# A change to a kernel

A Trainium2 kernel in raw Bass. Each change is traced through the code before it is run; then its result is given, and at the end why.

## The inputs

From the reference program:

~~~python
kernel_name = 'mk_gps_d1_gnn_r32_85af66'
~~~

The reference program's inputs, by name, type and shape:

~~~text
x: float32 [3125, 256]
src: int32 [50000]
dst: int32 [50000]
L0_gnn_W1: float32 [256, 128]
L0_gnn_b1: float32 [128]
L0_gnn_W2: float32 [128, 256]
L0_gnn_b2: float32 [256]
L0_mix_t: float32 [4]
L0_mix_w_qkv: float32 [256, 384]
L0_mix_mem_kv: float32 [2, 4, 32, 4]
L0_mix_w_out: float32 [128, 256]
L0_mix_b_out: float32 [256]
L0_mix_g_out: float32 [256]
L0_mix_g_pre: float32 [256]
L0_ffn_router_w: float32 [8, 256]
L0_ffn_w1: float32 [8, 256, 256]
L0_ffn_b1: float32 [8, 256]
L0_ffn_w2: float32 [8, 256, 256]
L0_ffn_b2: float32 [8, 256]
~~~

## The kernel

This version passes the check below. Parts that the changes do not touch are left out, as marked.

~~~python
from contextlib import ExitStack
import concourse.bass as bass
from concourse import mybir
ALU = mybir.AluOpType
ACT = mybir.ActivationFunctionType
AX = mybir.AxisListType
F32 = mybir.dt.float32
BF16 = mybir.dt.bfloat16
F16 = mybir.dt.float16
F32R = mybir.dt.float32r
I32 = mybir.dt.int32
P = 128
NODES, DIM, HID, EDGES = 3125, 256, 128, 50000
HEADS, HEAD_DIM, MEM = 4, 32, 4
EXPERTS = 8
W = 5
PT = 125
C = 5
SLOTS = C * W
# ... lines 20 to 24 left out
CH = STEPS // P
KEYS = SLOTS * W
NO_NODE = 4000
NO_KEY = 1000.0
UNIT = 8
# ... lines 30 to 48 stand in the diff
    def __init__(self, eng, sem):
        self.eng, self.sem, self.n, self.base = eng, sem, 0, 0
    def did(self, ins):
        ins.then_inc(self.sem, 1)
        self.n += 1
    def wait(self):
        self.eng.wait_ge(self.sem, self.base + self.n)
# ... lines 56 to 60 left out
def gps_layer(nc, x, src, dst, gnn_w1, gnn_b1, gnn_w2, gnn_b2, w_qkv, mem_kv, w_out, b_out, g_out,
              g_pre, router_w, moe_w1, moe_b1, moe_w2, moe_b2, out):
    ctx = ExitStack()
    with ctx:
        def sb(name, shape, dt, scope=ctx):
            return scope.enter_context(nc.sbuf_tensor(name, shape, dt))
        def sem(name):
            return ctx.enter_context(nc.semaphore(name))
        psA, psB, psC, psD = (ctx.enter_context(nc.psum_tensor(f"ps{n}", [P, 1024], F32)) for n in "ABCD")
        ident = sb("ident", [P, P], F32)
        ident_row = sb("ident_row", [P, P], F32)
# ... lines 72 to 87 left out
        stats = sb("stats", [P, SLOTS, 6], F32)
        mv = sb("mv", [P, SLOTS, 2], F32)
        rstd = sb("rstd", [P, SLOTS], F32)
        small = sb("small", [P, 4, SLOTS], F32)
# ... lines 92 to 98 stand in the diff
        HOT_BYTES = 2 * UNIT * 2 * P * 2
        HS2_BYTES = SLOTS * 2 * HID * 2
        COUNTS_AT = SUMS_BYTES + HS2_BYTES + HOT_BYTES + 2 * 2 * HID * 4
        with ExitStack() as st:
            used = 0
            def early(name, shape, dt):
                nonlocal used
                size = {F32: 4, I32: 4, F16: 2, BF16: 2}[dt]
                for n in shape[1:]:
                    size *= n
                used += size
                return sb(name, shape, dt, st)
# ... lines 111 to 123 left out
            prev_w = early("prev_w", [P, TCH], I32)
            w_of_s = early("w_of_s", [P, CH], F32)
# ... lines 126 to 132 stand in the diff
            wcat = early("wcat", [P, 2, HID + QKV], F32)
# ... lines 134 to 142 left out
            qred = early("qred", [P, SLOTS * HEADS], F32)
            ctx_sb = early("ctx_sb", [P, P + 1], F32)
            ctx_m = early("ctx_m", [P, P], F32)
# ... lines 146 to 152 stand in the diff
            up_to(SUMS_BYTES, "hs2")
# ... lines 154 to 176 left out
        with ExitStack() as st:
# ... lines 178 to 181 left out
            hs2 = sb("hs2", [P, SLOTS, 2, HID], F16, st)
            hot = sb("hot", [P, 2, UNIT // PAIR, 2, P, PAIR], BF16, st)
            sum_both = sb("sum_both", [P, 2, 2 * HID], F32, st)
# ... lines 185 to 198 stand in the diff
            member = sb("member", [P, W, EXPERTS], BF16, st)
# ... lines 200 to 208 left out
            pick = sb("pick", [P, 2, W, EXPERTS], F32, st)
            picked = sb("picked", [P, 2, W, EXPERTS], F32, st)
            place_of = sb("place_of", [P, W, EXPERTS], F32, st)
            place_f = sb("place_f", [P, 2, W], F32, st)
            place = sb("place", [P, 2, SLOTS], I32, st)
# ... lines 214 to 220 left out
            past_n = sb("past_n", [1, MOE_TILES, EXPERTS], F32, st)
            tile_e = sb("tile_e", [1, MOE_TILES], F32, st)
            tile_n = sb("tile_n", [1, MOE_TILES], F32, st)
# ... lines 224 to 238 stand in the diff
            g_sb = sb("g_sb", [P, 2, 2, SLOT], F32, st)
            h_hi = sb("h_hi", [P, 2, 2, SLOT], F32R, st)
            h_lo = sb("h_lo", [P, 2, 2, SLOT], F32R, st)
            y = sb("y", [P, 3, 2, DIM], F32, st)
        pads = sem("pads")
# ... lines 244 to 247 left out
        in_w1, in_w2 = sem("in_w1"), sem("in_w2")
        vector_done = sem("vector_done")
# ... lines 250 to 288 left out
        acc_mixed = sem("acc_mixed")
# ... lines 290 to 293 left out
        summed = sem("summed")
# ... lines 295 to 298 left out
        tok_ok = sem("tok_ok")
# ... lines 300 to 302 left out
        w_hi_ok = sem("w_hi_ok")
        w_lo_ok = sem("w_lo_ok")
# ... lines 305 to 313 left out
        members_ok = sem("members_ok")
        weights_in_row = sem("weights_in_row")
        rank_in = sem("rank_in")
        place_ok = sem("place_ok")
        total_in = sem("total_in")
        table_ok = sem("table_ok")
        spread = sem("spread")
        tok_transposed = sem("tok_transposed")
        slots_in = [sem(f"slots_in{b}") for b in range(X_BUFS)]
# ... lines 323 to 338 stand in the diff
        hs_high_ok = sem("hs_high_ok")
# ... lines 340 to 345 left out
        second_sums_ok = sem("second_sums_ok")
# ... lines 347 to 353 stand in the diff
        TOKEN_PARTS = ((0, 0, W, psA[:, 0:W * P]), (1, 0, 3, psA[:, W * P:8 * P]), (1, 3, W, psC[:, DIM:2 * DIM]))
        LOGITS, RANKS, TOTAL = psC[0:PT, 512:512 + W * EXPERTS], psC[0:PT, 576:576 + W * EXPERTS], psC[0:1, 640:640 + EXPERTS]
# ... lines 356 to 359 left out
        acc_v = acc[:, :, :].rearrange("p (c m) f -> p c (m f)", m=W)
# ... lines 361 to 366 left out
        def sum_place(k, g):
            return sum_both[:, (SG * k + g) % 2, 0:HID * len(SUM_GROUPS[g])]
        @block.sync
        def _(sp):
# ... lines 371 to 377 stand in the diff
                sp.dma_start(e_sb[n_last:n_last + 1, TCH - 1, 0:tail], e[(full + n_last) * P:EDGES].rearrange("(p e) -> p e", p=1)).then_inc(in_edges, 16)
            ends = dst[0:(EDGES // P) * P].rearrange("(t e) -> t e", e=P)[:, P - 1:P]
            sp.dma_start(prev_dst[1:P, 0:1], ends[0:P - 1, :], allow_slow_non_contiguous=True).then_inc(in_edges, 16)
# ... lines 381 to 384 left out
            for lo, hi in ((0, 112), (112, PT)):
                sp.dma_start(acc_v[lo:hi], x_v[lo:hi]).then_inc(in_x, 16)
            loads = [
# ... lines 388 to 394 left out
                (b2_all[:, :], gnn_b2.rearrange("(a f) -> a f", a=1).to_broadcast([P, DIM])),
                (bout_all[:, :], b_out.rearrange("(a f) -> a f", a=1).to_broadcast([P, DIM])),
                (gout_all[:, :], g_out.rearrange("(a f) -> a f", a=1).to_broadcast([P, DIM])),
# ... lines 398 to 419 stand in the diff
                sp.wait_ge(kept_ok[k], 16)
# ... lines 421 to 465 stand in the diff
            pool.iota(iota_s[:, :], [[1, STEPS]], base=0, channel_multiplier=0, **kw).then_inc(consts, 1)
            pool.iota(t_of16[:, :], [[P, TCH]], base=0, channel_multiplier=1, **kw).then_inc(consts, 1)
            pool.iota(s_of[:, :], [[P, CH]], base=0, channel_multiplier=1, **kw).then_inc(consts, 1)
            pool.iota(ident_row[:, :], [[1, P]], base=0, channel_multiplier=0, **kw).then_inc(consts, 1)
            pool.iota(ident_col[:, :], [[0, 1]], base=0, channel_multiplier=1, **kw).then_inc(consts, 1)
            pool.iota(iota_j[:, :, :], [[1, P], [0, PAIR]], base=0, channel_multiplier=0, **kw).then_inc(consts, 1)
            pool.memset(ones16[:, :], 1.0).then_inc(consts, 1)
# ... lines 473 to 497 stand in the diff
        @block.vector
        def _(v):
# ... lines 500 to 505 left out
            v.tensor_scalar(ident[:], ident_row[:], ident_col[:], None, ALU.is_equal).then_inc(ident_ok, 1)
# ... lines 507 to 532 left out
            v.scalar_tensor_tensor(r_in[:], outside[:], NO_KEY, psB[:], ALU.mult, ALU.add).then_inc(q_used, 1)
            v.wait_ge(q_spread, 3)
            v.scalar_tensor_tensor(key, outside[:].rearrange("p (g s) -> p g s", s=PAIR), NO_KEY,
                                   psC[:].rearrange("p (g s) -> p g s", s=PAIR), ALU.mult, ALU.add).then_inc(q_used, 1)
# ... lines 537 to 671 left out
            def hs_low(c, n):
                v.wait_ge(hs_high_ok, n + 1)
                v.scalar_tensor_tensor(hs2[0:PT, bass.ds(W * c, W), 1, :], hs[0:PT, bass.ds(W * c, W), :], scale[0:PT, 0:1],
                                       hs2[0:PT, bass.ds(W * c, W), 0, :], ALU.mult, ALU.subtract).then_inc(hs_low_ok, 1)
            v.wait_ge(attention_pe, 2)
            kv_ = qkv[0:PT, :, HID:2 * HID]
            for c in range(C):
                kc = kv_[:, W * c:W * c + W, :]
                v.tensor_tensor(kc, kc, psA[0:PT, 256:256 + HID].unsqueeze(1).to_broadcast([PT, W, HID]), ALU.subtract).then_inc(k_sub, 1)
            v.nop().then_inc(attention_dve, 1)
            v.tensor_copy(memvT[:, 0:P], psB[0:MEM, 256:256 + P]).then_inc(attention_dve, 1)
            st.did(v.tensor_copy(memkT[:], psB[0:MEM, 0:P]))
            st.wait()
            v.tensor_tensor(memkT[:], memkT[:], psA[0:MEM, 256:256 + HID], ALU.subtract).then_inc(attention_dve, 1)
# ... lines 686 to 702 left out
            v.tensor_copy(ctxT[:], psB[:, 0:P]).then_inc(attention_dve, 1)
# ... lines 704 to 712 stand in the diff
                v.wait_ge(attended, g + 1)
                v.tensor_tensor(mix[0:PT, n0:n0 + tiles, :], (psC, psB)[g % 2][0:PT, 0:DIM * tiles].rearrange("p (t f) -> p t f", f=DIM),
                                bout_all[0:PT, :].unsqueeze(1).to_broadcast([PT, tiles, DIM]), ALU.add).then_inc(attended_ok, 1)
# ... lines 716 to 724 left out
            v.wait_ge(projected_h_ok, SLOTS)
            st.wait()
            def sums_add(nth, g):
                v.wait_ge(sums_out, SG * nth + g + 1)
                to = sum_place(nth, g).rearrange("p (d f) -> p d f", f=HID)
                v.tensor_tensor(to, sum_parts(g)[:, :, 0, :], to, ALU.add).then_inc(sums_added, 1)
            def sums_low(chunk, nth, g):
                v.wait_ge(sums_high_ok, SG * nth + g + 1)
                v.scalar_tensor_tensor(sum_part(1, chunk, g), sum_place(nth, g), 1.0 / P, sum_part(0, chunk, g),
                                       ALU.mult, ALU.subtract).then_inc(sums_low_ok, 1)
            for layer in range(2):
                if layer == 0:
                    due = {UNITS // 2 - 1: 0, UNITS - 3: 1}
                    for k in range(CH):
# ... lines 739 to 750 left out
                        if k == CH - 1:
# ... lines 752 to 756 left out
                            sums_low(k, k, SG - 1)
                        else:
                            sums_low(k, k, SG - 2)
# ... lines 760 to 765 stand in the diff
                post_v = post[0:PT, :].rearrange("p (d f) -> p d f", d=W)
                if layer == 0:
                    for c in range(C):
# ... lines 769 to 778 left out
                        v.scalar_tensor_tensor(hs[0:PT, bass.ds(W * c, W), :], post_v, 0.0, dv, ALU.max, ALU.mult).then_inc(hs_ok, 1)
# ... lines 780 to 787 left out
            v.wait_ge(consts, CONSTS + 1)
# ... lines 789 to 798 stand in the diff
                st.did(v.tensor_copy(logit[0:PT], LOGITS.rearrange("p (n e) -> p n e", e=EXPERTS)))
                st.wait()
                for d in range(W):
                    st.did(v.max(top[0:PT, d, :], logit[0:PT, d, :]))
                st.wait()
                for d in range(W):
                    st.did(v.max_index(topi[0:PT, d, :], top[0:PT, d, :], logit[0:PT, d, :]))
                v.tensor_tensor(gap[0:PT], top[0:PT, :, 1], top[0:PT, :, 0], ALU.subtract).then_inc(logit_ok, 1)
                st.wait()
                for j in range(2):
                    st.did(v.tensor_tensor(pick[0:PT, j], ident_row[0:PT, 0:EXPERTS].unsqueeze(1).to_broadcast([PT, W, EXPERTS]),
                                           topi[0:PT, :, j:j + 1].to_broadcast([PT, W, EXPERTS]), ALU.is_equal))
                st.wait()
                v.tensor_tensor(member[0:PT], pick[0:PT, 0], pick[0:PT, 1], ALU.add).then_inc(member_ok, 1)
                v.wait_ge(prob_exp, c + 1)
                st.did(v.tensor_scalar(gap[0:PT], odds[0:PT], 1.0, None, ALU.add))
                st.wait()
                st.did(v.reciprocal(share[0:PT, 0], gap[0:PT]))
                st.wait()
# ... lines 818 to 825 stand in the diff
                                       region_at[0:PT].unsqueeze(1).to_broadcast([PT, W, EXPERTS]), ALU.add))
                st.did(v.tensor_reduce(members[0:PT], member[0:PT].rearrange("p n e -> p e n"), AX.X, ALU.add))
                st.wait()
                v.tensor_tensor(passed[0:PT], passed[0:PT], members[0:PT], ALU.add).then_inc(members_ok, 1)
                st.did(v.tensor_tensor(picked[0:PT], pick[0:PT], place_of[0:PT].unsqueeze(1).to_broadcast([PT, 2, W, EXPERTS]), ALU.mult))
                st.wait()
                st.did(v.tensor_reduce(place_f[0:PT], picked[0:PT], AX.X, ALU.add))
                st.wait()
                v.tensor_copy(place[0:PT, :, W * c:W * c + W], place_f[0:PT]).then_inc(place_ok, 1)
# ... lines 835 to 841 stand in the diff
                for d in NODE_ORDER:
# ... lines 843 to 848 left out
                for d in range(W):
# ... lines 850 to 880 stand in the diff
            st.did(v.tensor_copy(tiles_i[:], tiles_f[:]))
# ... lines 882 to 894 left out
            v.tensor_scalar(tab_e[:], tile_e[:], EXPERTS - 1.0, None, ALU.min).then_inc(table_ok, 1)
# ... lines 896 to 902 left out
            v.tensor_scalar(tab_r[:], tile_at_r[:], float(EXPERTS * REGION), None, ALU.min).then_inc(table_ok, 1)
            v.wait_ge(table_ok, 2)
            for t in range(-2, MOE_TILES):
                if t + 2 < MOE_TILES:
                    n = t + 2
                    v.wait_ge(slots_high_ok, n + 1)
                    if n >= 2:
                        v.wait_ge(upped, 2 * n - 2)
                    v.tensor_tensor(xT_lo[:, n % 2], psA[:, 512 * (n % 2):512 * (n % 2) + 512].rearrange("p (k s) -> p k s", k=2),
                                    xT_hi[:, n % 2].bitcast(F32), ALU.subtract).then_inc(slots_low_ok, 1)
# ... lines 913 to 920 stand in the diff
                    v.wait_ge(hidden_high_ok, n + 1)
# ... lines 922 to 931 stand in the diff
            for q, ps in ((q_wt, psA), (q_r, psB), (q_key, psC), (q_b, psD)):
# ... lines 933 to 1048 left out
            def add_sum(buf, i, nth):
                g, a, d = SUM_LIST[i]
                first, last = d == SUM_GROUPS[g][0], d == SUM_GROUPS[g][-1]
# ... lines 1052 to 1070 left out
            for layer in range(2):
                if layer == 0:
# ... lines 1073 to 1083 left out
                    pe.wait_ge(sums_low_ok, SG * CH)
# ... lines 1085 to 1087 left out
                else:
# ... lines 1089 to 1094 left out
                    pe.wait_ge(sums_low_ok, SG * (2 * CH - 1))
            def merge_transposed(c):
                if c:
                    pe.wait_ge(second_sums_ok, 2 * c)
                for d in range(W):
# ... lines 1100 to 1102 left out
                    for k in SECOND_ORDER:
                        if k == SECOND_ORDER[-1] and c == 0 and d == 0:
                            pe.wait_ge(sums_low_ok, SG * 2 * CH)
# ... lines 1106 to 1109 left out
            def times_w2(c):
# ... lines 1111 to 1114 left out
                    pe.wait_ge(token_full_ok, 3 * (c - 1))
                for d in NODE_ORDER:
# ... lines 1117 to 1136 stand in the diff
                m.then_inc(logit_in, 1)
            def ranks(c):
                pe.wait_ge(member_ok, c + 1)
                pe.matmul(RANKS, before[0:PT, 0:PT], member[0:PT, :, :].rearrange("p n e -> p (n e)"), start=True, stop=False, skip_group_check=True)
                if c:
                    pe.wait_ge(members_ok, c)
                    pe.matmul(RANKS.rearrange("p (n e) -> p n e", e=EXPERTS), all_ones[0:PT, 0:PT], passed[0:PT, :].unsqueeze(1).to_broadcast([PT, W, EXPERTS]),
                              start=False, stop=False, skip_group_check=True)
                for d in range(W - 1):
                    m = pe.matmul(RANKS[:, EXPERTS * (d + 1):].rearrange("p (n e) -> p n e", e=EXPERTS), all_ones[0:PT, 0:PT],
                                  member[0:PT, d:d + 1, :].to_broadcast([PT, W - 1 - d, EXPERTS]), start=False, stop=d == W - 2, skip_group_check=True)
                m.then_inc(rank_in, 1)
# ... lines 1149 to 1170 stand in the diff
            def expert_of(n):
                return pe.value_load(tab_e[0:1, n:n + 1], min_val=0, max_val=EXPERTS - 1)
            for t in range(-2, MOE_TILES):
                if t + 2 < MOE_TILES:
                    n = t + 2
                    pe.wait_ge(slots_in[n % X_BUFS], 16 * (n // X_BUFS + 1))
                    if n >= 2:
                        pe.wait_ge(slots_low_ok, n - 1)
                    for q in range(2):
                        for k in range(2):
                            at = 512 * (n % 2) + SLOT * k + P * q
                            m = pe.transpose(psA[:, at:at + P], xs[:, n % X_BUFS, q, P * k:P * k + P], ident[:, :])
# ... lines 1183 to 1189 stand in the diff
                        if n:
# ... lines 1191 to 1197 stand in the diff
                    e = expert_of(t)
                    pe.wait_ge(hidden_low_ok, t + 1)
                    if t >= 2:
# ... lines 1201 to 1211 stand in the diff
            sa = Steps(act, scalar_done)
# ... lines 1213 to 1217 left out
            def xn_copy(n):
# ... lines 1219 to 1221 left out
                act.copy(xnT[:, n % 2, :, :], psB[:, 512 * (n % 2):512 * (n % 2) + 256].rearrange("p (k q) -> p k q", k=2)[:, :, 0:PT]).then_inc(xn_transposed_ok, 1)
            def q_exponential(c):
                act.wait_ge(q_sub, c + 1)
# ... lines 1225 to 1232 stand in the diff
                act.wait_ge(built, 2 * unit + 2)
                act.copy(counts[:, k % BUFFERS, UNIT * u:UNIT * u + UNIT, :].rearrange("p (h s) j -> p h (s j)", h=2),
                         (psA, psD)[unit % 2][:, :].rearrange("p (h x) -> p h x", h=2)[:, :, 0:GROUP * KEYS]).then_inc(counts_ok, 1)
            xn_copy(0)
            for n in range(SLOTS):
# ... lines 1238 to 1240 left out
                act.copy(hs[0:PT, n, :], psC[0:PT, 512 * (n % 2):512 * (n % 2) + HID]).then_inc(projected_h_ok, 1)
# ... lines 1242 to 1257 left out
            def hs_high(layer):
                act.wait_ge(scale_ok, layer + 1)
                with act.Fori(0, C) as c:
                    act.activation(hs2[0:PT, bass.ds(W * c, W), 0, :], hs[0:PT, bass.ds(W * c, W), :], ACT.Copy, scale=scale[0:PT, 0:1]).then_inc(hs_high_ok, 1)
# ... lines 1262 to 1267 left out
            for g, (n0, tiles) in enumerate(TILE_GROUPS):
# ... lines 1269 to 1271 left out
                act.copy(qT[:, g % 2, 0:PT * tiles], psD[:, 512 * (g % 2):512 * (g % 2) + PT * tiles]).then_inc(q_transposed_ok, 1)
# ... lines 1273 to 1276 left out
            sa.wait()
# ... lines 1278 to 1280 left out
            for layer in range(2):
                def sums_high(chunk, nth, g):
                    if SG * nth + g >= 2:
                        act.wait_ge(sums_low_ok, SG * nth + g - 1)
                    act.wait_ge(summed, SG * nth + g + 1)
                    act.copy(sum_place(nth, g).rearrange("p (d f) -> p d f", f=HID), sum_parts(g)[:, :, 1, :]).then_inc(sums_out, 1)
                    act.wait_ge(sums_added, SG * nth + g + 1)
                    act.activation(sum_part(0, chunk, g), sum_place(nth, g), ACT.Copy, scale=1.0 / P).then_inc(sums_high_ok, 1)
                if layer == 0:
                    due = {UNITS // 2 - 1: 0, UNITS - 3: 1}
                    for k in range(CH):
# ... lines 1292 to 1295 left out
                        for g in range(SG - 1 if k < CH - 1 else 0, SG):
# ... lines 1297 to 1302 stand in the diff
                            sums_high(k, CH + i, g)
            def agg_copy(c):
                act.wait_ge(merged, C + c + 1)
                act.wait_ge(second_in, c + 1)
                act.copy(aggT[:, 0:4, 0:PT], psD[:, 0:4 * PT].rearrange("p (d q) -> p d q", d=4)).then_inc(second_sums_ok, 1)
                act.copy(aggT[:, 4, 0:PT], psD[:, 512:512 + PT]).then_inc(second_sums_ok, 1)
# ... lines 1309 to 1311 left out
            def token_copies(c):
                act.wait_ge(tok_transposed, c + 1)
                if c:
                    act.wait_ge(logit_in, c)
# ... lines 1316 to 1345 stand in the diff
                    act.wait_ge(slots_transposed, n + 1)
# ... lines 1347 to 1357 stand in the diff
                    for h in range(2):
                        act.wait_ge(upped, 2 * n + h + 1)
                        act.activation(g_sb[:, n % 2, h, :], psB[:, 512 * h:512 * h + SLOT], ACT.Gelu,
                                       bias=bias_now[:, n % 2, h:h + 1]).then_inc(hidden_ok, 1)
                    act.wait_ge(hidden_ok, 2 * n + 2)
                    act.copy(h_hi[:, n % 2], g_sb[:, n % 2]).then_inc(hidden_high_ok, 1)
# ... lines 1364 to 1384 left out
~~~

## The check

Each version is built for the chip and then run in the instruction-level simulator with its race detector on. The run must end, and the outputs must be finite and agree with the reference within bounds. A version can fail by a data race, a semaphore race, a deadlock, NaN or inf, wrong values, a read of memory that it has not written, or a refusal by the build. The simulator fills memory that was never written with NaN and refuses most reads of bytes that still belong to an earlier tile. The race detector takes semaphore waits and drains, with what follows from them, as order. Queue order serves between TensorE's matmuls and transposes, except in the row-tile case below; on another engine it does not order a compute instruction's write after an earlier compute instruction's read, whatever the distance. It also counts as data races, when nothing orders them, two engines on one PSUM bank and 32-partition quadrant, reads included; two matmuls from different row tiles of one tiling mode into one bank and quadrant; and two Pool instructions in which different Q7 cores both read or both write the same 16 partitions, the cores being counted from each operand's start partition. A wait on an engine's compute instruction covers its earlier compute instructions. Most reads of SBUF or PSUM bytes last written under another tensor's name are refused, padding included.

## Change 1, to the kernel above

~~~diff
--- before.py
+++ after.py
@@ -30,19 +30,19 @@
 GROUP = 4
 UNITS = P // UNIT
 PAIR = 2
-BUFFERS = 3
+BUFFERS = 2
 SPILLED = CH - BUFFERS
 SECOND_ORDER = [*range(SPILLED, CH), *range(SPILLED)]
 SUM_GROUPS = ((0, 1), (2, 3), (4,))
 SG = len(SUM_GROUPS)
 QKV = 3 * HID
-ROW = DIM + EXPERTS + 1
+ROW = DIM + 2 * EXPERTS
 SLOT = 256
 REGION = -(-NODES // SLOT) * SLOT
 MOE_TILES = (2 * NODES + EXPERTS * (SLOT - 1)) // SLOT
 X_BUFS = 4
-SKIP = 4095
-assert SKIP >= NODES
+SKIP = 8191
+assert SKIP >= 2 * NODES
 assert EDGE_TILES + WINDOWS - 1 <= STEPS and SLOTS * PT == NODES
 TILE_GROUPS = [(n, min(4, SLOTS - n)) for n in range(0, SLOTS, 4)]
 class Steps:
@@ -92,7 +92,6 @@
         mnorm = sb("mnorm", [P, SLOTS], F32)
         xnorm = sb("xnorm", [P, SLOTS], F32)
         wr = sb("wr", [P, 2, EXPERTS], F32)
-        eb2 = sb("eb2", [3 * 32, DIM], F32R)
         eb1 = sb("eb1", [P, 2 * EXPERTS], F32)
         SUMS_BYTES = (2 * CH * W * HID * 2 + W * HID * 4 + W * P * 4)
         COUNTS_BYTES = KEYS * P * 2
@@ -126,7 +125,6 @@
             cnt = early("cnt", [P, CH * W], F16)
             b2_all = early("b2_all", [P, DIM], F32)
             bout_all = early("bout_all", [P, DIM], F32)
-            eb2_raw = early("eb2_raw", [3 * 32, DIM], F32)
             rw_nat = early("rw_nat", [EXPERTS, DIM], F32)
             eb1_nat = early("eb1_nat", [2 * EXPERTS, P], F32)
             xnT = early("xnT", [P, 2, 2, PT], F32)
@@ -146,7 +144,7 @@
             ctxT = early("ctxT", [P, P], F32)
             wmix = early("wmix", [P, DIM], F32)
             zinv = early("zinv", [P, 1], F32)
-            zeros = early("zeros", [P, 130], F32)
+            zeros = early("zeros", [P, 136], F32)
             wout = early("wout", [P, DIM], F32)
             qT = early("qT", [P, 2, 4 * PT], F32)
             gout_all = early("gout_all", [P, DIM], F32)
@@ -185,14 +183,31 @@
             counts = sb("counts", [P, BUFFERS, P, KEYS], F16, st)
             counts5 = counts[:, :, :, :].rearrange("p r s (a d) -> p r a d s", d=W)
         slots = nc.dram_tensor("expert_slots", [EXPERTS * REGION + SLOT, ROW], F32).ap()
+        expert_out = nc.dram_tensor("expert_out", [2 * NODES, DIM], F32).ap()
         kept = nc.dram_tensor("kept_counts", [SPILLED, P, P * KEYS], F16).ap()
+        W_BYTES = EXPERTS * 2 * DIM * 4
         with ExitStack() as st:
-            w_hi = sb("w_hi", [P, 2, EXPERTS, 2, DIM], F32R, st)
+            sb("before_b2", [P, HS2_BYTES], mybir.dt.uint8, st)
+            b2_rows = sb("b2_rows", [P, EXPERTS, DIM], F32, st)
+            sb("before_w1", [P, COUNTS_AT - SUMS_BYTES - HS2_BYTES - EXPERTS * DIM * 4], mybir.dt.uint8, st)
+            with ExitStack() as late:
+                with ExitStack() as raw:
+                    w1_raw = sb("w1_raw", [P, EXPERTS, 2, DIM], F32, raw)
+                w1_split = sb("w1_split", [P, 2, EXPERTS, 2, DIM], F32R, late)
+                with ExitStack() as tokens:
+                    rows = sb("rows", [P, C, W, ROW], F32, tokens)
+                    tokT = sb("tokT", [P, 2, W * PT], F32, tokens)
+                xs = sb("xs", [P, X_BUFS, 2, ROW], F32, late)
+                w1_now = sb("w1_now", [P, 2, 2, 2, DIM], F32R, late)
+                xT_lo = sb("xT_lo", [P, 2, 2, SLOT], F32R, late)
+            with ExitStack() as last:
+                back = sb("back", [P, C, 2, W * DIM], F32, last)
+            LATE = 2 * W_BYTES + C * W * ROW * 4 + 2 * W * PT * 4
+            sb("before_w2", [P, LATE], mybir.dt.uint8, st)
             with ExitStack() as raw:
-                w_raw = sb("w_raw", [P, 2, EXPERTS, 2, DIM], F32, raw)
-            w_lo = sb("w_lo", [P, 2, EXPERTS, 2, DIM], F32R, st)
-            rows = sb("rows", [P, 2, W, ROW], F32, st)
-            tokT = sb("tokT", [P, 2, W * PT], F32, st)
+                w2_raw = sb("w2_raw", [P, EXPERTS, 2, DIM], F32, raw)
+            w2_lo = sb("w2_lo", [P, EXPERTS, 2, DIM], F32R, st)
+            w2_hi = sb("w2_hi", [P, EXPERTS, 2, DIM], F32R, st)
             row_of = sb("row_of", [P, SLOTS], F32, st)
             before = sb("before", [P, P], BF16, st)
             all_ones = sb("all_ones", [P, P], BF16, st)
@@ -224,15 +239,9 @@
             tile_at_r = sb("tile_at_r", [1, MOE_TILES], F32, st)
             tab_e = sb("tab_e", [1, MOE_TILES], I32, st)
             tab_r = sb("tab_r", [1, MOE_TILES], I32, st)
-            b2_raw = sb("b2_raw", [64, EXPERTS * DIM], F32, st)
-            b2_both = sb("b2_both", [64, EXPERTS, DIM], F32R, st)
-            b2_ones = sb("b2_ones", [64, P], F32R, st)
-            w1_now = sb("w1_now", [P, 2, 2, 2, DIM], F32R, st)
             bias_now = sb("bias_now", [P, 2, 2], F32, st)
             gate = sb("gate", [P, 2, 2], F32, st)
             to_row = sb("to_row", [P, 3, 2], I32, st)
-            xs = sb("xs", [P, X_BUFS, 2, ROW], F32, st)
-            xT_lo = sb("xT_lo", [P, 2, 2, SLOT], F32R, st)
         experts_from.close()
         with ExitStack() as st:
             xT_hi = sb("xT_hi", [P, 2, 2, SLOT], F32R, st)
@@ -323,16 +332,19 @@
         slots_transposed = sem("slots_transposed")
         slots_high_ok = sem("slots_high_ok")
         slots_low_ok = sem("slots_low_ok")
-        b2_clear = sem("b2_clear")
         in_b2 = sem("in_b2")
-        b2_ok = sem("b2_ok")
-        w1_now_in = [sem(f"w1_now_in{b}") for b in range(2)]
+        b2_added = sem("b2_added")
+        w1_now_ok = sem("w1_now_ok")
         gate_row_ok = sem("gate_row_ok")
         gate_ok = sem("gate_ok")
         upped = sem("upped")
         down = sem("down")
         y_ok = sem("y_ok")
-        added = sem("added")
+        returned = [sem(f"returned{b}") for b in range(3)]
+        back_in = [sem(f"back_in{c}") for c in range(C)]
+        out_ready = sem("out_ready")
+        acc_tok_ok = sem("acc_tok_ok")
+        first_back_ok = sem("first_back_ok")
         merged = sem("merged")
         merge_used = sem("merge_used")
         hs_ok = sem("hs_ok")
@@ -347,7 +359,6 @@
         second_in = sem("second_in")
         second_ok = sem("second_ok")
         stored = sem("stored")
-        tok_added = sem("tok_added")
         kept_ok = [sem(f"kept_ok{k}") for k in range(SPILLED)]
         back_ok = [sem(f"back_ok{k}") for k in range(SPILLED)]
         block = ctx.enter_context(nc.Block())
@@ -371,7 +382,7 @@
             full = (TCH - 1) * P
             n_last = EDGES // P - full
             tail = EDGES - (EDGES // P) * P
-            sp.wait_ge(pads, 4)
+            sp.wait_ge(pads, 3)
             for e_sb, e in ((e_dst, dst), (e_src, src)):
                 sp.dma_start(e_sb[:, 0:TCH - 1, :], e[0:full * P].rearrange("(c p e) -> p c e", p=P, e=P)).then_inc(in_edges, 16)
                 sp.dma_start(e_sb[0:n_last, TCH - 1, :], e[full * P:(full + n_last) * P].rearrange("(p e) -> p e", e=P)).then_inc(in_edges, 16)
@@ -398,22 +409,22 @@
                 (gpre[:, 0:1], g_pre[0:P].rearrange("(p a) -> p a", a=1)),
                 (gpre[:, 1:2], g_pre[P:DIM].rearrange("(p a) -> p a", a=1)),
                 (rw_nat[:, :], router_w),
-                (eb2_raw[0:EXPERTS, :], moe_b2),
-                (eb2_raw[32:32 + EXPERTS, :], moe_b2),
-                (eb2_raw[64:64 + EXPERTS, :], moe_b2),
                 (eb1_nat[:, :], moe_b1.rearrange("e (h p) -> (e h) p", p=P)),
             ]
             for to, frm in loads:
                 sp.dma_start(to, frm).then_inc(in_w, 16)
-            assert len(loads) == 17
+            assert len(loads) == 14
             sp.wait_ge(zeros_ok, 1)
             sp.wait_ge(in_x, 32)
             for e in range(EXPERTS + 1):
                 size = REGION if e < EXPERTS else SLOT
-                run = 130 if e < EXPERTS else 106
+                run = 136
                 sp.dma_start(slots[REGION * e:REGION * e + size, :].rearrange("(p s) f -> p (s f)", p=P).rearrange("p (a b) -> p a b", b=run),
                              zeros[:, 0:run].unsqueeze(1).to_broadcast([P, size * ROW // P // run, run])).then_inc(zeroed, 16)
             for k in range(SPILLED):
+                if k == 1:
+                    sp.wait_ge(acc_mixed, C)
+                    sp.dma_start(w2_raw[:, :, :, :].rearrange("p e k f -> p (e k) f"), moe_w2.rearrange("e (k p) f -> p (e k) f", p=P)).then_inc(in_w2, 16)
                 sp.wait_ge(counts_ok, UNITS * (k + 1))
                 sp.dma_start(kept[k], counts[:, k % BUFFERS].rearrange("p s j -> p (s j)")).then_inc(kept_ok[k], 16)
             for k in range(SPILLED):
@@ -421,45 +432,38 @@
                 sp.wait_ge(summed, SG * (CH + k + 1))
                 sp.dma_start(counts[:, (SPILLED + k) % BUFFERS].rearrange("p s j -> p (s j)"),
                              kept[k]).then_inc(back_ok[k], 16)
-            sp.wait_ge(summed, SG * 2 * CH)
-            for i, w, loaded in ((0, moe_w1, in_w1), (1, moe_w2, in_w2)):
-                sp.dma_start(w_raw[:, i, :, :, :].rearrange("p e k f -> p (e k) f"), w.rearrange("e (k p) f -> p (e k) f", p=P)).then_inc(loaded, 16)
+            sp.wait_ge(summed, SG * (2 * CH - 1))
+            sp.dma_start(w1_raw[:, :, :, :].rearrange("p e k f -> p (e k) f"), moe_w1.rearrange("e (k p) f -> p (e k) f", p=P)).then_inc(in_w1, 16)
+            sp.dma_start(b2_rows[:, :, :].rearrange("p e f -> p (e f)"),
+                         moe_b2.rearrange("(a e) f -> a (e f)", a=1).to_broadcast([P, EXPERTS * DIM])).then_inc(in_b2, 16)
+            sp.wait_ge(table_ok, 2)
+            sp.wait_ge(spread, 16 * 2 * SLOTS)
+            for n in range(MOE_TILES):
+                at = sp.value_load(tab_r[0:1, n:n + 1], min_val=0, max_val=EXPERTS * REGION)
+                if n >= X_BUFS:
+                    sp.wait_ge(slots_transposed, n - X_BUFS + 1)
+                    sp.wait_ge(gate_ok, n - X_BUFS + 1)
+                    sp.wait_ge(gate_row_ok, n - X_BUFS + 1)
+                sp.dma_start(xs[:, n % X_BUFS], slots[bass.ds(at, SLOT), :].rearrange("(p q) f -> p q f", q=2)).then_inc(slots_in[n % X_BUFS], 16)
+            for b in range(3):
+                sp.wait_ge(returned[b], 32 * ((MOE_TILES - b + 2) // 3))
+            back_v = expert_out.rearrange("(j c p m) f -> p c j (m f)", j=2, p=PT, m=W)
             out_v = out.rearrange("(c p m) f -> p c (m f)", p=PT, m=W)
-            sp.wait_ge(b2_clear, 1)
-            for part in range(2):
-                sp.dma_start(b2_raw[32 * part:32 * part + 1, :], moe_b2.rearrange("(a e) f -> a (e f)", a=1)).then_inc(in_b2, 16)
             for c in range(C):
-                sp.wait_ge(tok_added, c + 1)
+                for lo, hi in ((0, 112), (112, PT)):
+                    sp.dma_start(back[lo:hi, c], back_v[lo:hi, c]).then_inc(back_in[c], 16)
+            for c in range(C):
+                sp.wait_ge(out_ready, c + 1)
                 for lo, hi in ((0, 112), (112, PT)):
                     sp.dma_start(out_v[lo:hi, c], acc_v[lo:hi, c]).then_inc(stored, 16)
-            sp.wait_ge(table_ok, 2)
-            sp.wait_ge(spread, 16 * 2 * SLOTS)
-            sp.wait_ge(w_lo_ok, 2)
-            for t in range(-2, MOE_TILES):
-                if t + 2 < MOE_TILES:
-                    n = t + 2
-                    at = sp.value_load(tab_r[0:1, n:n + 1], min_val=0, max_val=EXPERTS * REGION)
-                    if n >= X_BUFS:
-                        sp.wait_ge(slots_transposed, n - X_BUFS + 1)
-                        sp.wait_ge(gate_ok, n - X_BUFS + 1)
-                        sp.wait_ge(gate_row_ok, n - X_BUFS + 1)
-                    sp.dma_start(xs[:, n % X_BUFS], slots[bass.ds(at, SLOT), :].rearrange("(p q) f -> p q f", q=2)).then_inc(slots_in[n % X_BUFS], 16)
-                if t >= 0:
-                    e = sp.value_load(tab_e[0:1, t:t + 1], min_val=0, max_val=EXPERTS - 1)
-                    if t >= 2:
-                        sp.wait_ge(upped, 2 * t - 2)
-                    for part, w in enumerate((w_hi, w_lo)):
-                        sp.dma_start(w1_now[:, t % 2, part].bitcast(F32), w[:, 0, bass.ds(e, 1), :, :].rearrange("p a k f -> p (a k) f").bitcast(F32)).then_inc(w1_now_in[t % 2], 16)
             sp.wait_ge(stored, 32 * C)
-            sp.wait_ge(added, 16 * 2 * MOE_TILES)
-        IN_W = 16 * 17
+        IN_W = 16 * 14
         IN_EDGES = 16 * 10
         @block.gpsimd
         def _(pool):
             pool.memset(e_dst[:, TCH - 1, :], NO_NODE).then_inc(pads, 1)
             pool.memset(e_src[:, TCH - 1, :], 0).then_inc(pads, 1)
             pool.memset(prev_dst[:, :], 0).then_inc(pads, 1)
-            pool.memset(eb2_raw[:, :], 0).then_inc(pads, 1)
             pool.memset(zeros[:, :], 0).then_inc(zeros_ok, 1)
             kw = dict(allow_small_or_imprecise_dtypes=True)
             pool.iota(t_of[:, :], [[P, TCH]], base=0, channel_multiplier=1, **kw).then_inc(consts, 1)
@@ -473,25 +477,21 @@
             pool.memset(ones_row[:, :], 1.0).then_inc(consts, 1)
             pool.wait_ge(summed, SG * 2 * CH)
             pool.iota(row_of[:, :].rearrange("p (c m) -> p c m", m=W), [[PT * W, C], [1, W]], base=-SKIP, channel_multiplier=W, **kw).then_inc(consts, 1)
-            pool.memset(b2_raw[:, :], 0).then_inc(b2_clear, 1)
             pool.wait_ge(zeroed, 16 * (EXPERTS + 1))
             for c in range(C):
-                pool.wait_ge(weights_in_row, c + 1)
+                pool.wait_ge(weights_in_row, 2 * c + 2)
                 pool.wait_ge(place_ok, c + 1)
                 for d in range(W):
                     for j in range(2):
                         n = W * c + d
-                        pool.indirect_dma_start(slots[:, :], bass.IndirectOffsetOnAxis(place[0:PT, j, n:n + 1], 0), rows[0:PT, c % 2, d, :],
+                        pool.indirect_dma_start(slots[:, :], bass.IndirectOffsetOnAxis(place[0:PT, j, n:n + 1], 0), rows[0:PT, c, d, :],
                                                 None).then_inc(spread, 16)
-            pool.wait_ge(stored, 32 * C)
             for t in range(MOE_TILES):
-                if t:
-                    pool.wait_ge(added, 16 * 2 * t)
+                pool.wait_ge(gate_row_ok, t + 1)
                 for q in range(2):
                     pool.wait_ge(y_ok, 2 * t + q + 1)
-                    pool.wait_ge(gate_row_ok, t + 1)
-                    pool.indirect_dma_start(out[:, :], bass.IndirectOffsetOnAxis(to_row[:, t % 3, q:q + 1], 0), y[:, t % 3, q, :], None,
-                                            bounds_check=NODES - 1, oob_is_err=False, compute_op=ALU.add).then_inc(added, 16)
+                    pool.indirect_dma_start(expert_out[:, :], bass.IndirectOffsetOnAxis(to_row[:, t % 3, q:q + 1], 0), y[:, t % 3, q, :], None,
+                                            bounds_check=2 * NODES - 1, oob_is_err=False).then_inc(returned[t % 3], 16)
         CONSTS = 9
         FIRST = 9
         assert FIRST + P // UNIT == SLOTS
@@ -704,9 +704,6 @@
             v.wait_ge(router_in, 1)
             v.tensor_copy(wr[:], psD[:, 0:2 * EXPERTS].rearrange("p (k e) -> p k e", k=2)).then_inc(router_ok, 1)
             v.tensor_copy(eb1[:], psD[:, 128:128 + 2 * EXPERTS]).then_inc(router_ok, 1)
-            st.did(v.tensor_copy(eb2[:], eb2_raw[:]))
-            st.wait()
-            st.did(v.tensor_tensor(eb2[32:64, :], eb2_raw[32:64, :], eb2[32:64, :].bitcast(F32), ALU.subtract))
             v.wait_ge(attention_pe, 5)
             v.tensor_copy(wmix[:], psB[:, 256:256 + DIM]).then_inc(attention_dve, 1)
             for g, (n0, tiles) in enumerate(TILE_GROUPS):
@@ -760,6 +757,9 @@
                             sums_add(k, SG - 1)
                 else:
                     for i, k in enumerate(SECOND_ORDER):
+                        if i == 1:
+                            v.wait_ge(w_hi_ok, 1)
+                            v.tensor_tensor(w2_lo[:], w2_raw[:], w2_hi[:].bitcast(F32), ALU.subtract).then_inc(w_lo_ok, 1)
                         for g in range(SG):
                             sums_add(CH + i, g)
                             sums_low(k, CH + i, g)
@@ -789,10 +789,11 @@
             st.did(v.tensor_scalar(before[:], ident_row[:], ident_col[:], None, ALU.is_gt))
             st.did(v.tensor_scalar(all_ones[:], ident_row[:], 0.0, 1.0, ALU.mult, ALU.add))
             st.did(v.tensor_scalar(region_at[:], ident_row[:, 0:EXPERTS], float(REGION), None, ALU.mult))
-            st.did(v.tensor_scalar(b2_ones[:], ident_row[0:64], 0.0, 1.0, ALU.mult, ALU.add))
             st.did(v.memset(passed[:], 0.0))
             st.did(v.tensor_tensor(upto[:], ident_row[0:1, 0:EXPERTS].unsqueeze(1).to_broadcast([1, EXPERTS, EXPERTS]),
                                    ident_row[0:1, 0:EXPERTS].unsqueeze(2).to_broadcast([1, EXPERTS, EXPERTS]), ALU.is_le))
+            v.wait_ge(w_hi_ok, 2)
+            v.tensor_tensor(w1_split[:, 0], w1_raw[:], w1_split[:, 1].bitcast(F32), ALU.subtract).then_inc(w_lo_ok, 1)
             st.wait()
             def router(c):
                 v.wait_ge(logit_in, c + 1)
@@ -818,8 +819,10 @@
                 st.did(v.tensor_tensor(share[0:PT, 1], odds[0:PT], share[0:PT, 0], ALU.mult))
                 st.wait()
                 st.did(v.tensor_tensor(picked[0:PT], pick[0:PT], share[0:PT].unsqueeze(3).to_broadcast([PT, 2, W, EXPERTS]), ALU.mult))
-                st.wait()
-                v.tensor_tensor(rows[0:PT, c % 2, :, DIM:DIM + EXPERTS], picked[0:PT, 0], picked[0:PT, 1], ALU.add).then_inc(weights_in_row, 1)
+                v.scalar_tensor_tensor(rows[0:PT, c, :, DIM + EXPERTS:ROW], pick[0:PT, 1], float(NODES),
+                                       row_of[0:PT, W * c:W * c + W].unsqueeze(2).to_broadcast([PT, W, EXPERTS]), ALU.mult, ALU.add).then_inc(weights_in_row, 1)
+                st.wait()
+                v.tensor_tensor(rows[0:PT, c, :, DIM:DIM + EXPERTS], picked[0:PT, 0], picked[0:PT, 1], ALU.add).then_inc(weights_in_row, 1)
             def slot_places(c):
                 v.wait_ge(rank_in, c + 1)
                 st.did(v.tensor_tensor(place_of[0:PT], RANKS.rearrange("p (n e) -> p n e", e=EXPERTS),
@@ -835,7 +838,7 @@
             st.wait()
             for c in range(C):
                 a = acc[0:PT, W * c:W * c + W, :]
-                tok = rows[0:PT, c % 2]
+                tok = rows[0:PT, c]
                 if c == 0:
                     v.wait_ge(acc_mixed, C)
                 v.wait_ge(second_in, c + 2)
@@ -850,31 +853,19 @@
                     st.did(v.bn_aggr(mv[0:PT, d, :], stats[0:PT, d, :]))
                 st.wait()
                 v.tensor_scalar(small[0:PT, 2, 0:W], mv[0:PT, 0:W, 1], 1e-5, None, ALU.add).then_inc(var_ok, 1)
-                if c >= 2:
-                    slot_places(c - 2)
+                if c >= 1:
+                    router(c - 1)
                 v.wait_ge(std_ok, c + 3)
                 st.did(v.reciprocal(rstd[0:PT, 0:W], small[0:PT, 3, 0:W]))
                 st.wait()
-                if c >= 2:
-                    v.wait_ge(spread, 16 * 2 * W * (c - 1))
                 for d in range(W):
                     v.tensor_scalar(tok[:, d, 0:DIM], a[:, d, :], mv[0:PT, d, 0:1], rstd[0:PT, d:d + 1], ALU.subtract, ALU.mult).then_inc(tok_ok, 1)
-                v.tensor_copy(tok[:, :, DIM + EXPERTS], row_of[0:PT, W * c:W * c + W]).then_inc(tok_ok, 1)
-                v.wait_ge(tok_ok, (W + 1) * (c + 1))
-                v.tensor_tensor(a, a, tok[:, :, 0:DIM], ALU.add).then_inc(tok_added, 1)
+                v.wait_ge(tok_ok, W * (c + 1))
+                v.tensor_tensor(a, a, tok[:, :, 0:DIM], ALU.add).then_inc(acc_tok_ok, 1)
                 if c >= 1:
-                    router(c - 1)
-            slot_places(C - 2)
+                    slot_places(c - 1)
             router(C - 1)
             slot_places(C - 1)
-            v.wait_ge(in_b2, 32)
-            st.did(v.tensor_copy(b2_both[:].rearrange("p e f -> p (e f)"), b2_raw[:]))
-            st.wait()
-            v.tensor_tensor(b2_both[32:64].rearrange("p e f -> p (e f)"), b2_raw[32:64], b2_both[32:64].rearrange("p e f -> p (e f)").bitcast(F32),
-                            ALU.subtract).then_inc(b2_ok, 1)
-            for n, i in enumerate((1, 0)):
-                v.wait_ge(w_hi_ok, n + 1)
-                v.tensor_tensor(w_lo[:, i], w_raw[:, i], w_hi[:, i].bitcast(F32), ALU.subtract).then_inc(w_lo_ok, 1)
             v.wait_ge(total_in, 1)
             st.did(v.tensor_scalar(tiles_f[:], TOTAL, 1.0 / SLOT, 0.498, ALU.mult, ALU.add))
             st.wait()
@@ -913,8 +904,9 @@
                 if t >= 0:
                     e = v.value_load(tab_e[0:1, t:t + 1], min_val=0, max_val=EXPERTS - 1)
                     if t >= 3:
-                        v.wait_ge(added, 16 * 2 * (t - 2))
-                    v.tensor_scalar(to_row[:, t % 3, :], xs[:, t % X_BUFS, :, DIM + EXPERTS], float(SKIP), None, ALU.add).then_inc(gate_row_ok, 1)
+                        v.wait_ge(returned[t % 3], 32 * (t // 3))
+                    v.tensor_scalar(to_row[:, t % 3, :], xs[:, t % X_BUFS, :, bass.ds(e + (DIM + EXPERTS), 1)].rearrange("p q a -> p (q a)"), float(SKIP), None,
+                                    ALU.add).then_inc(gate_row_ok, 1)
                     v.tensor_copy(gate[:, t % 2, :], xs[:, t % X_BUFS, :, bass.ds(DIM + e, 1)].rearrange("p q a -> p (q a)")).then_inc(gate_ok, 1)
                 if 0 <= t + 1 < MOE_TILES:
                     n = t + 1
@@ -922,10 +914,24 @@
                     v.tensor_tensor(h_lo[:, n % 2], g_sb[:, n % 2], h_hi[:, n % 2].bitcast(F32), ALU.subtract).then_inc(hidden_low_ok, 1)
                 if t >= 0:
                     v.wait_ge(gate_ok, t + 1)
+                    if t == 0:
+                        v.wait_ge(in_b2, 16)
                     for q in range(2):
                         v.wait_ge(down, 2 * t + q + 1)
-                        v.tensor_scalar(y[:, t % 3, q, :], (psC, psD)[q][:, 512 * (t % 2):512 * (t % 2) + DIM], gate[:, t % 2, q:q + 1], None,
-                                        ALU.mult).then_inc(y_ok, 1)
+                        v.tensor_tensor(y[:, t % 3, q, :], (psC, psD)[q][:, 512 * (t % 2):512 * (t % 2) + DIM],
+                                        b2_rows[:, bass.ds(e, 1), :].rearrange("p a f -> p (a f)"), ALU.add).then_inc(b2_added, 1)
+                    for q in range(2):
+                        v.wait_ge(b2_added, 2 * t + q + 1)
+                        v.tensor_scalar(y[:, t % 3, q, :], y[:, t % 3, q, :], gate[:, t % 2, q:q + 1], None, ALU.mult).then_inc(y_ok, 1)
+            for c in range(C):
+                a = acc_v[0:PT, c]
+                v.wait_ge(acc_tok_ok, c + 1)
+                v.wait_ge(back_in[c], 32)
+                v.tensor_tensor(a, a, back[0:PT, c, 0], ALU.add).then_inc(first_back_ok, 1)
+            for c in range(C):
+                a = acc_v[0:PT, c]
+                v.wait_ge(first_back_ok, c + 1)
+                v.tensor_tensor(a, a, back[0:PT, c, 1], ALU.add).then_inc(out_ready, 1)
         @block.tensor
         def _(pe):
             pe.wait_ge(q_ready, 1)
@@ -1117,20 +1123,20 @@
                     m = pe.matmul(w2_out(d), aggT[:, d, 0:PT], w2g[:], start=True, stop=True)
                 m.then_inc(second_in, 1)
             def token_transposes(c):
-                pe.wait_ge(tok_ok, (W + 1) * (c + 1))
+                pe.wait_ge(tok_ok, W * (c + 1))
                 if c:
                     pe.wait_ge(token_full_ok, 3 * c)
                 for j in range(2 * W):
                     if j == 8:
                         pe.wait_ge(second_ok, W * min(c + 1, C - 1) + 1)
                     o = psA[:, P * j:P * j + PT] if j < 8 else psC[:, DIM + P * (j - 8):DIM + P * (j - 8) + PT]
-                    m = pe.transpose(o, rows[0:PT, c % 2, j % W, P * (j // W):P * (j // W) + P], ident[0:PT, 0:PT])
+                    m = pe.transpose(o, rows[0:PT, c, j % W, P * (j // W):P * (j // W) + P], ident[0:PT, 0:PT])
                 m.then_inc(tok_transposed, 1)
             THREE = ((0, 0), (0, 1), (1, 0))
             def logits(c):
                 pe.wait_ge(token_full_ok, 3 * c + 3)
                 if c:
-                    pe.wait_ge(place_ok, c)
+                    pe.wait_ge(weights_in_row, 2 * c)
                 for d in range(W):
                     for k in range(2):
                         m = pe.matmul(LOGITS[:, EXPERTS * d:EXPERTS * d + EXPERTS], tokT[:, k, PT * d:PT * d + PT], wr[:, k, :], start=(k == 0), stop=(k == 1))
@@ -1149,22 +1155,19 @@
             merge_transposed(0)
             for c in range(C):
                 times_w2(c)
-                if c >= 2:
-                    ranks(c - 2)
                 if c >= 1:
                     token_transposes(c - 1)
+                    logits(c - 1)
                 if c < C - 1:
                     merge_transposed(c + 1)
                 if c >= 1:
-                    logits(c - 1)
+                    ranks(c - 1)
             token_transposes(C - 1)
-            ranks(C - 2)
             logits(C - 1)
             ranks(C - 1)
             pe.wait_ge(members_ok, C)
             pe.matmul(TOTAL, all_ones[0:PT, 0:1], passed[0:PT, :], start=True, stop=True).then_inc(total_in, 1)
             pe.wait_ge(w_lo_ok, 2)
-            pe.wait_ge(b2_ok, 1)
             pe.wait_ge(table_ok, 2)
             pe.wait_ge(token_full_ok, 3 * C)
             pe.wait_ge(second_ok, W * C)
@@ -1183,7 +1186,7 @@
                     m.then_inc(slots_transposed, 1)
                 if 0 <= t + 1 < MOE_TILES:
                     n = t + 1
-                    pe.wait_ge(w1_now_in[n % 2], 32 * (n // 2 + 1))
+                    pe.wait_ge(w1_now_ok, n + 1)
                     pe.wait_ge(slots_low_ok, n + 1)
                     for h in range(2):
                         at = 512 * h
@@ -1191,7 +1194,7 @@
                             pe.wait_ge(hidden_ok, 2 * n + h - 1)
                         for i, (a, b) in enumerate(THREE):
                             for k in range(2):
-                                m = pe.matmul(psB[:, at:at + SLOT], w1_now[:, n % 2, a, k, P * h:P * h + P],
+                                m = pe.matmul(psB[:, at:at + SLOT], w1_now[:, n % 2, 1 - a, k, P * h:P * h + P],
                                               (xT_hi, xT_lo)[b][:, n % 2, k, :], start=(i == 0 and k == 0), stop=(i == 2 and k == 1))
                         m.then_inc(upped, 1)
                 if t >= 0:
@@ -1201,11 +1204,10 @@
                         pe.wait_ge(y_ok, 2 * t - 2)
                     for q in range(2):
                         o = (psC, psD)[q][:, 512 * (t % 2):512 * (t % 2) + DIM]
-                        pe.matmul(o, b2_ones[:, :], b2_both[:, bass.ds(e, 1), :].rearrange("p a f -> p (a f)"), start=True, stop=False)
                         for i, (a, b) in enumerate(THREE):
                             for k in range(2):
                                 m = pe.matmul(o, (h_hi, h_lo)[a][:, t % 2, k, P * q:P * q + P],
-                                              (w_hi, w_lo)[b][:, 1, bass.ds(e, 1), k, :].rearrange("p a f -> p (a f)"), start=False, stop=(i == 2 and k == 1))
+                                              (w2_hi, w2_lo)[b][:, bass.ds(e, 1), k, :].rearrange("p a f -> p (a f)"), start=(i == 0 and k == 0), stop=(i == 2 and k == 1))
                         m.then_inc(down, 1)
         @block.scalar
         def _(act):
@@ -1225,8 +1227,6 @@
                 act.activation(qkv[0:PT, W * c:W * c + W, 0:HID], qkv[0:PT, W * c:W * c + W, 0:HID], ACT.Exp).then_inc(q_exp, 1)
             def take_counts(unit):
                 k, u = unit // UNITS, unit % UNITS
-                if u == 0 and k == 2:
-                    act.wait_ge(acc_mixed, C)
                 if u == 0 and k >= BUFFERS:
                     act.wait_ge(summed, SG * (k - BUFFERS + 1))
                     act.wait_ge(kept_ok[k - BUFFERS], 16)
@@ -1297,6 +1297,8 @@
                             sums_high(k, k, g)
                     hs_high(1)
                 else:
+                    act.wait_ge(in_w2, 16)
+                    act.copy(w2_hi[:], w2_raw[:]).then_inc(w_hi_ok, 1)
                     act.wait_ge(merged, C)
                     for i, k in enumerate(SECOND_ORDER):
                         for g in range(SG):
@@ -1316,30 +1318,28 @@
                 for k, d0, d1, ps in TOKEN_PARTS:
                     act.copy(tokT[:, k, PT * d0:PT * d1].rearrange("p (d q) -> p d q", q=PT),
                              ps.rearrange("p (d q) -> p d q", q=P)[:, :, 0:PT]).then_inc(token_full_ok, 1)
-            def weights_high(i):
-                act.wait_ge((in_w1, in_w2)[i], 16)
-                act.copy(w_hi[:, i], w_raw[:, i]).then_inc(w_hi_ok, 1)
             def odds_exp(c):
                 act.wait_ge(logit_ok, c + 1)
                 act.activation(odds[0:PT], gap[0:PT], ACT.Exp).then_inc(prob_exp, 1)
+            act.wait_ge(in_w1, 16)
+            act.copy(w1_split[:, 1], w1_raw[:]).then_inc(w_hi_ok, 1)
             agg_copy(0)
             for c in range(C):
+                if c >= 1:
+                    token_copies(c - 1)
                 std(c)
                 if c >= 1:
-                    token_copies(c - 1)
+                    odds_exp(c - 1)
                 if c < C - 1:
                     agg_copy(c + 1)
-                if c == 1:
-                    weights_high(1)
-                if c >= 1:
-                    odds_exp(c - 1)
             token_copies(C - 1)
             odds_exp(C - 1)
             act.wait_ge(merged, 2 * C)
-            weights_high(0)
             act.preload_act_table(ACT.Gelu)
             act.wait_ge(router_ok, 2)
             act.wait_ge(table_ok, 2)
+            act.wait_ge(spread, 16 * 2 * SLOTS)
+            act.wait_ge(w_lo_ok, 2)
             for t in range(-2, MOE_TILES):
                 if t + 2 < MOE_TILES:
                     n = t + 2
@@ -1347,11 +1347,12 @@
                     if n >= 2:
                         act.wait_ge(upped, 2 * n - 2)
                     act.copy(xT_hi[:, n % 2], psA[:, 512 * (n % 2):512 * (n % 2) + 512].rearrange("p (k s) -> p k s", k=2)).then_inc(slots_high_ok, 1)
+                    e = act.value_load(tab_e[0:1, n:n + 1], min_val=0, max_val=EXPERTS - 1)
+                    act.copy(w1_now[:, n % 2], w1_split[:, :, bass.ds(e, 1), :, :].rearrange("p s a k f -> p s (a k) f")).then_inc(w1_now_ok, 1)
+                    sa.did(act.copy(bias_now[:, n % 2, :], eb1[:, bass.ds(2 * e, 2)]))
+                    sa.wait()
                 if 0 <= t + 1 < MOE_TILES:
                     n = t + 1
-                    e = act.value_load(tab_e[0:1, n:n + 1], min_val=0, max_val=EXPERTS - 1)
-                    sa.did(act.copy(bias_now[:, n % 2, :], eb1[:, bass.ds(2 * e, 2)]))
-                    sa.wait()
                     if n >= 2:
                         act.wait_ge(hidden_low_ok, n - 1)
                         act.wait_ge(down, 2 * n - 2)
~~~

### Trace

1. The diff, hunk by hunk.
- Constants: `BUFFERS` 3→2, `ROW` 265→272, `SKIP` 8191.
- `eb2` and `eb2_raw` go, `zeros` becomes 136 wide, `pads` needs 3, there are 14 loads.
- New layout: `b2_rows`, `w1_raw`/`w1_split`, `rows` with C buffers, `tokT`, `xs`, `w1_now`, `xT_lo`, `back`, `w2_raw`/`w2_lo`/`w2_hi`; DRAM `expert_out`.
- Semaphores: `returned`, `back_in`, `out_ready`, `acc_tok_ok`, `first_back_ok`, `b2_added`, `w1_now_ok`.
- Sync: early `w2_raw` load, `w1_raw` and `b2_rows` loads, slot loads, read-back, store.
- Pool: plain scatter into `expert_out`.
- Vector: weight splits move, row ids are written per expert, `router` and `slot_places` are reordered, bias add, final adds.
- PE: `logits` waits on `weights_in_row` in place of `place_ok`; new call order; `w2_hi`/`w2_lo`.
- Scalar: the `acc_mixed` wait goes, weight copies move, the `w1_now` copy is added and the `bias_now` copy moves.

2. Counts. `loads` loses three entries, 17→14, and `IN_W = 16 * 14`. Three `pads` memsets remain. REGION is 3328: 3328·272/128 = 7072 = 52·136, and 256·272/128 = 544 = 4·136. `tok_ok` now rises W per chunk, and both waiters use `W * (c + 1)`. `MOE_TILES` = 8290//256 = 32. The `returned` waits are 32·11, 32·11 and 32·10, matching tiles t%3 = 0, 1, 2.

3. Layout, as offsets from `COUNTS_AT`. One `counts` buffer is 128·125·2 = 32000 B, two are 64000. `LATE` = 32768 + 27200 + 5000 = 64968, so `w2_raw` (16384 B) lies past both buffers. It lies inside the old third buffer, whose first writer waited on `acc_mixed, C`; `sp.wait_ge(acc_mixed, C)` carries that wait over. `b2_rows` (8192 B) sits 12800 B in, on `hot` (8192 B), and is loaded after `summed`. The space total cannot be formed, since lines are left out. The new block is 120776 B against the old 81136 plus 37664 removed, about 2 KiB of growth.

4. Does `w1_raw` overwrite a live `counts` buffer? It covers bytes 0–16384, buffer 0. The last chunk of `SECOND_ORDER` is k = SPILLED−1, in buffer (2·SPILLED−1)%2 = 1. Buffer 0 is last read by sum number 2·CH−2, and `sp.wait_ge(summed, SG * (2 * CH - 1))` covers it. `w1_split[:, 1]` (16384–32768) reaches 768 B into buffer 1. Its `act.copy` follows the last `sums_high`, which waited on `summed` at `SG * 2 * CH`. The PE's buffer index for the second layer is left out.

5. Reuse of `rows`. `xs` (8704 B), `w1_now` (8192 B) and `xT_lo` (4096 B) start at 32768, over `rows`. Sync and scalar both wait `spread, 16 * 2 * SLOTS`; `xT_lo` follows `slots_high_ok`. `back` (51200 B) covers `w1_split`, `xs`, `w1_now` and part of `xT_lo`. It is loaded after all three `returned` totals, which follow `y_ok`, `down` and `upped` of tile 31.

6. Can the new order deadlock? Trip c = 1: vector takes `second_in`, raises `second_ok` and `var_ok`, then `router(0)` waits on `logit_in` 1. PE runs `times_w2(1)`, then `token_transposes(0)` (needs `tok_ok` 5 and `second_ok` 6, both raised already), then `logits(0)` (needs `token_full_ok` 3). Scalar runs `token_copies(0)`, `std(1)`, `odds_exp(0)`, so `prob_exp` arrives. `merge_transposed(2)` needs `second_sums_ok` 4, from `agg_copy(1)` in trip 0. `ranks(0)` needs `member_ok` 1, and vector's `slot_places(0)` needs `rank_in` 1. Trips 2 to 4 repeat this with shifted counts, and every wait has an earlier producer.

7. The changed wait in `logits`. `LOGITS` is `psC[0:PT, 512:552]` and `RANKS` is `psC[0:PT, 576:616]`: the same 2 KiB bank, partitions 0–124. The Trainium skill's page "PSUM — Partial Sum Buffer" states that two engines on one bank and quadrant collide even at different columns. `slot_places(c - 1)` reads `RANKS` on vector. The old `pe.wait_ge(place_ok, c)` held `logits(c)` behind that read. The new `pe.wait_ge(weights_in_row, 2 * c)` covers `router(c - 1)` only, which vector issues before `slot_places(c - 1)`. Does another wait cover the read?

8. Trips c = 1 to 3. `logits(c)` follows `token_transposes(c)`, whose j = 8 waits `second_ok, W * min(c + 1, C - 1) + 1`: 11, 16, 21. The increment itself is left out, but the final `pe.wait_ge(second_ok, W * C)` gives five per trip. These values are therefore the first increment of vector trips 2, 3 and 4, each after `slot_places(0)`, `(1)` and `(2)`. A wait on a vector compute instruction covers its earlier compute instructions, so these three are ordered.

9. Trip c = 4. `min(5, 4)` = 4 gives 21 again, the top of vector trip 4. Vector trip 4 runs: `second_ok` 21–25, `var_ok`, `router(3)`, `tok_ok` 21–25, `acc_tok_ok`, and then `slot_places(3)`. PE runs `ranks(3)`, `token_transposes(4)`, `logits(4)`. Besides `member_ok` 4, `members_ok` 3 and `token_full_ok` 12, all raised before `slot_places(3)`, its waits are:
- `tok_ok` 25, raised before `slot_places(3)`.
- `second_ok` 21, also before it.
- `weights_in_row` 8, from `router(3)`.
- `token_full_ok` 15, from `token_copies(4)`, whose printed waits are `tok_transposed` 5 and `logit_in` 4. Scalar's earlier waits reach vector only as far as `var_ok` and `logit_ok` 4.

None of them follows `slot_places(3)`. `members_ok` 4 is first waited on in `ranks(4)`, after `logits(4)`. The PE write of `LOGITS` and the vector read of `RANKS` share a bank and quadrants with no order between them, on any schedule.

10. Other accesses to that bank. `ranks(c)` waits on `member_ok`, which follows the copy out of `LOGITS`. `TOTAL` waits on `members_ok, C`, which follows the last read of `RANKS`.

11. Expert loop on scalar. `w1_now[:, n % 2]` is rewritten after `upped, 2 * n - 2`, which is both halves of tile n−2. `bias_now[:, n % 2]` was last read by the Gelu of tile n−2, followed by `act.wait_ge(hidden_ok, 2 * n + 2)` in that trip. `w1_split[:, 0]` holds the low part and is covered by `w_lo_ok, 2`; index `1 - a` gives the high part for a = 0. The copy reads F32R at a register offset with no bitcast. The Trainium skill does not say whether ScalarE accepts that, so it stays an open risk of refusal.

12. Values and the tail. The row id is node − 8191 + 3125·`pick[1]`, plus 8191: 0–6249, each written once. Zeroed slots give 8191 and are skipped by `bounds_check`. `y[t % 3]` is rewritten after `returned[t % 3], 32 * (t // 3)`, a semaphore per slot. `b2_added` orders the gate multiply after the bias add, `acc_tok_ok` and `first_back_ok` order the in-place adds, and `out_ready` orders the store after them. `w_hi_ok` 1 is w2 and 2 is w1, as vector expects.

13. Weighing. A refusal of the F32R copy, or for the 2 KiB of growth, would come first, but no printed line shows either. The unordered pair of step 9, `logits(4)` against the `RANKS` read in `slot_places(3)`, does not depend on timing and is met before the expert loop. The forecast is a data race, a PSUM bank conflict on the second bank of `psC`.

Verdict before the run: it fails with a data race (chance of passing: 10 in 100).

### Result

The version failed with a data race.

~~~text
PsumBankConflict: PSUM bank conflict (core 0): PE WRITE(psC) and the earlier DVE READ(psC) both use PSUM bank 5, partitions 0-31, and nothing orders them: the earlier instruction is DVE instruction #740 and engine PE is only synchronized with DVE instructions through #738.
Prior Instruction I-2419 : DVE TensorTensor wait:S[rank_in]>=4 out=[dt.float32@place_of_set:[[40, 125], [1, 40]]] in=[dt.float32@psC_set+576:[[1024, 125], [1, 40]], dt.float32@region_at_set:[[8, 125], [0, 5], [1, 8]]] op=AluOpType.add  update:S[vector_done]++1
Current Instruction I-8577 :  PE Matmult wait:S[weights_in_row]>=8 out=[dt.float32@psC_set+512:[[1024, 125], [1, 8]]] in=[dt.float32@wr_set:[[16, 128], [1, 8]], dt.float32@tokT_set:[[1250, 128], [1, 125]]] start_tensor_calc=True stop_tensor_calc=False tile_size=(128, 128) tile_position=(0, 0) 
~~~

## Trying a fix

Step 9 found this: the DVE read waiting `rank_in` >= 4 at `psC` + 576 is `slot_places(3)`, and the PE write waiting `weights_in_row` >= 8 at `psC` + 512 is `logits(4)`. The PE wait must follow that read; `place_ok` 4 does.

~~~diff
--- before.py
+++ after.py
@@ -1137,5 +1137,5 @@
                 pe.wait_ge(token_full_ok, 3 * c + 3)
                 if c:
-                    pe.wait_ge(weights_in_row, 2 * c)
+                    pe.wait_ge(place_ok, c)
                 for d in range(W):
                     for k in range(2):
~~~

`place_ok` c ends `slot_places(c - 1)`, so it covers the `RANKS` read and, through vector order, `router(c - 1)`. No deadlock follows: `ranks(c - 1)` is issued before `logits(c)`, also at c = 4, and `slot_places(c - 1)` needs nothing from `logits(c)`. No space or count changes. The expert loop, the early `w2_raw` load over left-out tensors and the F32R copy with a register offset have not been proven, so a hidden second fault remains the main risk. Chance of passing: 73 in 100.

The patched version passed the check.

The pass confirms that `place_ok` gives the missing order, and the check found no second fault; the patched version was not run on a chip. It cures the fault by restoring the old wait. It orders slightly more than the `RANKS` read needs: at c = 4 `logits(c)` now also waits for the place arithmetic of `slot_places(3)`. At c = 1 to 3 the `second_ok` wait of step 8 already came after that arithmetic. `pe.wait_ge(members_ok, c)` would also do, since that count rises after the read. The rest of the change stands.

## Why change 1 failed

The rule is that two engines on one PSUM bank and 32-partition quadrant need an order, even at disjoint columns; it comes from the check and the Trainium skill's page "PSUM — Partial Sum Buffer". Before the change, `pe.wait_ge(place_ok, c)` gave that order, and for the last chunk no other wait takes its place.

A chip is exposed too: by that page, accesses that overlap in time raise `PSUM_COLLISION` and the reader can get wrong data, here slot places (not run on a chip).

The trace in hindsight. Step 9 decided it, after step 7 found the shared bank; both hold.

Steps 6, 8 and 9 inferred five `second_ok` increments per trip from the final wait, and step 9 took scalar's waits in `std` unseen. The placement in step 3 and the buffer index in step 4 rested on left-out lines. The 12800 B that step 3 gives for `b2_rows` counts from the start of the block, not from `COUNTS_AT` as that step's heading says. The block grows by 1976 B per partition, but steps 3 and 13 did not subtract the 1024 B of the removed `eb2`, which stood outside the block; that leaves 952 B. The build accepted the F32R copy doubted in step 11 and the space doubted in step 13; both stand in the patched version, which passed. The trace named no second fault, and the run showed none.

To carry over. When a wait before a matmul into a shared PSUM bank is swapped for another semaphore, list every other engine's access to that bank in the same quadrants, at any column, and check that each one issued for earlier work is still ordered before the matmul, by the new count or by another wait. Run the last trip separately where a clamped index such as `min(c + 1, C - 1)` stops a covering wait from advancing.
